# A change to a kernel

A Trainium2 kernel in raw Bass. Each change is traced through the code before it is run; then its result is given, and at the end why.

## The inputs

From the reference program:

~~~python
kernel_name = 'mk_conv_preact_d1_conv_nhwc768_28fe0a'
_drawn_inputs = setup_inputs
def setup_inputs(seed: int = 0):
    np.random.seed(seed)
    _w = jnp.asarray
    def _rec_inputs():
        import jax
        import jax.numpy as jnp
        _gk = jax.random.key(seed)
        x = -4.65e-05 + 0.9999 * jax.random.normal(jax.random.fold_in(_gk, 1), (16, 64, 64, 768), jnp.float32)
        return x
    x = _rec_inputs()
    def _L0_conv_setup():
        import jax, jax.numpy as jnp
        import numpy as np
        B, H, W, D, R, E, K = (16, 64, 64, 768, 16, 4, 3)
        def conv2d(x, w, b):
            y = jax.lax.conv_general_dilated(x, w, window_strides=(1, 1), padding='SAME', dimension_numbers=('NCHW', 'OIHW', 'NCHW'))
            return y + b[None, :, None, None]
        key = jax.random.key(seed)
        ks = jax.random.split(key, 6)
        return {'x': jax.random.normal(ks[0], (B, H, W, D), jnp.float32), 'conv1_w': jax.random.normal(ks[1], (R, D, 1, 1), jnp.float32) * 0.02, 'conv1_b': jnp.zeros((R,), jnp.float32), 'convl_w': jax.random.normal(ks[2], (R, R, K, K), jnp.float32) * 0.05, 'convl_b': jnp.zeros((R,), jnp.float32), 'conv2_w': jax.random.normal(ks[3], (D, R, 1, 1), jnp.float32) * 0.05, 'conv2_b': jnp.zeros((D,), jnp.float32), 'H_w': jax.random.normal(ks[4], (E, R), jnp.float32) * 0.1, 'H_b': jnp.zeros((E,), jnp.float32)}
    _L0_conv_all = _L0_conv_setup()
    _L0_conv_in = {k: v for k, v in _L0_conv_all.items() if k in ('conv1_w', 'conv1_b', 'convl_w', 'convl_b', 'conv2_w', 'conv2_b', 'H_w', 'H_b', )}
    del _L0_conv_all
    return {
        "x": x,
        "L0_conv_conv1_w": _L0_conv_in["conv1_w"],
        "L0_conv_conv1_b": _L0_conv_in["conv1_b"],
        "L0_conv_convl_w": _L0_conv_in["convl_w"],
        "L0_conv_convl_b": _L0_conv_in["convl_b"],
        "L0_conv_conv2_w": _L0_conv_in["conv2_w"],
        "L0_conv_conv2_b": _L0_conv_in["conv2_b"],
        "L0_conv_H_w": _L0_conv_in["H_w"],
        "L0_conv_H_b": _L0_conv_in["H_b"],
    }
def setup_inputs(seed=0):
    import zlib
    import numpy as np
    out = dict(_drawn_inputs(seed))
    spreads = {'L0_conv_conv1_b': (0.0, 0.372),
     'L0_conv_convl_b': (0.0, 0.283),
     'L0_conv_conv2_b': (0.0, 0.1),
     'L0_conv_H_b': (0.0, 0.8)}
    factors = {'L0_conv_H_w': 8.0}
    for name, (base, spread) in spreads.items():
        noise = np.random.default_rng([zlib.crc32(name.encode()), seed]).standard_normal(out[name].shape)
        drawn = base * np.exp(spread * noise) if base else spread * noise
        out[name] = jnp.asarray(drawn.astype(out[name].dtype))
    for name, factor in factors.items():
        out[name] = (out[name] * factor).astype(out[name].dtype)
    return out
~~~

## The kernel

This version passes the check below. Parts that the changes do not touch are left out, as marked.

~~~python
from contextlib import ExitStack
import concourse.bass as bass
from concourse import mybir
F32 = mybir.dt.float32
F32R = mybir.dt.float32r
ALU = mybir.AluOpType
ACT = mybir.ActivationFunctionType
AX = mybir.AxisListType
P = 128
B, HH, WW, D = 16, 64, 64, 768
R, E = 16, 4
G = 32
CG = D // G
KB = D // P
NH = P // R
NB = HH // NH
PIX = NB * WW
QN = 4
TILES = HH * WW // P
SPS = TILES // QN
CHUNKS = SPS // 2
SLOTS = 12
LOW = 8
# ... lines 24 to 31 stand in the diff
UP, HERE, DOWN, FROM_ABOVE, FROM_BELOW, TOP, BOTTOM = range(7)
MAT_ROW_TAP = [LEFT, MID, RIGHT, LEFT, RIGHT, LEFT_EDGE, RIGHT_EDGE]
SAME, ABOVE, BELOW, FIRST, LAST = range(5)
MAT_MASK = [SAME, SAME, SAME, ABOVE, BELOW, FIRST, LAST]
def resize_taps():
    coef = []
    for e in range(E):
# ... lines 39 to 41 left out
        for d in (-1, 0, 1):
            inner = {-1: 0.0, 0: 0.0, 1: 0.0}
            first = last = 0.0
            for k in sampled:
                at = (k + d + 0.5) / f - 0.5
# ... lines 47 to 61 left out
def column_ranges(ax):
    return {LEFT: (slice(1, WW), slice(0, WW - 1)), MID: (slice(0, WW), slice(0, WW)),
            RIGHT: (slice(0, WW - 1), slice(1, WW)), LEFT_EDGE: (slice(0, 1), slice(0, 1)),
            RIGHT_EDGE: (slice(WW - 1, WW), slice(WW - 1, WW))}[ax]
def blk_ranges(m):
    return {UP: (slice(1, NB), slice(0, NB - 1)), HERE: (slice(0, NB), slice(0, NB)),
# ... lines 68 to 74 stand in the diff
    out_v = out.rearrange(slots_of, q=QN, p=2, j=4, bb=2)
    coef = resize_taps()
    ctx = ExitStack()
    scratch = ExitStack()
    with ctx:
        def sb(name, shape, dt=F32, stack=ctx):
            return stack.enter_context(nc.sbuf_tensor(name, shape, dt))
        def sem(name):
            return ctx.enter_context(nc.semaphore(name))
# ... lines 84 to 95 stand in the diff
        w1T = sb("w1T", [P, KB, R], stack=scratch)
# ... lines 97 to 123 stand in the diff
        all_one = sb("all_one", [P, P], F32R)
        w2_raw = sb("w2_raw", [P, KB, R])
        row_kind = sb("row_kind", [P, 4])
        w2_rep = sb("w2_rep", [P, KB, P])
# ... lines 128 to 134 stand in the diff
        add_ps = flat_ps[:, 0:2, 0:D]
        spread_ps = flat_ps[:, 2, :].rearrange("p (n c) -> p n c", n=2)
        img_v = img_ps[:, :].rearrange("p (k w) -> p k w", w=WW)
# ... lines 138 to 152 stand in the diff
        projected = sem("projected")
        moments_summed = sem("moments_summed")
        variance_ready = sem("variance_ready")
        deviation_ready = sem("deviation_ready")
        w1_ready = sem("w1_ready")
        xc_copied = sem("xc_copied")
        vector_step = sem("vector_step")
        pool_step = sem("pool_step")
        logits_done = sem("logits_done")
        logits_max = sem("logits_max")
# ... lines 163 to 175 stand in the diff
        lo_ready = sem("lo_ready")
        spread_done = sem("spread_done")
        es4_ready = sem("es4_ready")
        expanded = sem("expanded")
        added = sem("added")
        stored = [sem(f"stored{n}") for n in range(LOW)]
        block = ctx.enter_context(nc.Block())
        @block.sync
        def _(sp):
            def load(sample, i, n):
                p, j = slot_place(i)
                sp.dma_start(slot(n), x_v[sample, p, j]).then_inc(loaded[n], 16)
            def load_sample(loop, turn, first):
                for i in range(SPS):
                    at = SPS * turn + i
                    if not (first and at < SLOTS):
                        if i % 2 == 0:
# ... lines 193 to 199 stand in the diff
            with sp.Fori(1, LOOPS) as loop:
                for turn in range(TURNS):
                    load_sample(loop, turn, False)
            load_sample(LOOPS, 0, False)
            def store(order, sample, i):
                p, j = slot_place(i)
                sp.wait_ge(added, order * TILES + (i + 1) * QN)
                sp.dma_start(out_v[sample, p, j], slot(i)).then_inc(stored[i], 16)
            def reload(order, sample, i):
                sp.wait_ge(stored[i], order * 16 + 16)
# ... lines 210 to 222 left out
            for i in range(SPS):
                sp.wait_ge(stored[i], 16 * B)
        @block.gpsimd
        def _(pool):
            done = [0]
            def link(ins):
# ... lines 229 to 299 stand in the diff
                            xT_ps[:, buf, q, half * P:(half + 1) * P],
                            slot((SPS * turn + 2 * c + half) % SLOTS)[:, q, k * P:(k + 1) * P], ident[:, :])
                last.then_inc(transposed, 1)
            def project_step(loop, turn, step):
                c, k = divmod(step, KB)
                n = turn * STEPS + step
                pe.wait_ge(xT_copied, loop * (TURNS * STEPS) + n + 1)
                for q in range(QN):
                    last = nc.tensor.matmul(
                        img_ps[32 * q:32 * q + 32, 2 * P * (c // 2):2 * P * (c // 2 + 1)],
                        w1[:, k, c % 2, :], xT[:, n % XT, q, :],
# ... lines 311 to 321 stand in the diff
                pe.wait_ge(w1_ready, loop * TURNS + turn + 1)
                for step in range(STEPS):
                    ahead = step + LEAD
                    if ahead < STEPS:
                        transpose_step(loop, turn, ahead)
                    elif more:
                        if turn + 1 < TURNS:
                            transpose_step(loop, turn + 1, ahead - STEPS)
                        else:
                            transpose_step(loop + 1, 0, ahead - STEPS)
                    project_step(loop, turn, step)
            for step in range(LEAD):
                transpose_step(0, 0, step)
            project_sample(0, 0, True)
            project_sample(0, 1, True)
            project_sample(0, 2, True)
            with pe.Fori(1, LOOPS) as loop:
# ... lines 339 to 355 stand in the diff
                        img_v[:, blk_out, col_out], band[:, m, ax].rearrange("p h r -> p (h r)"),
                        xc_v[:, order, blk_in, col_in],
                        start=((m, ax) == CONV[0]), stop=((m, ax) == CONV[-1]))
                return last
            def spread_sample(order):
                pe.wait_ge(hi_ready, order + 1)
                pe.wait_ge(lo_ready, order + 1)
                for q in range(QN):
                    if q >= 2:
                        pe.wait_ge(es4_ready, order * QN + q - 1)
# ... lines 366 to 368 left out
            def expand_slot(order, i):
                p, j = slot_place(i)
                for q in range(QN):
                    n = i * QN + q
                    if i == 0:
                        pe.wait_ge(es4_ready, order * QN + q + 1)
                    if not (isinstance(order, int) and order == 0 and n < 2):
                        pe.wait_ge(added, order * TILES + n - 1)
                    for part in (slice(0, 512), slice(512, D)):
                        nc.tensor.matmul(add_ps[:, n % 2, part], all_one[:, :], b2[:, part], start=True, stop=False)
                        last = nc.tensor.matmul(add_ps[:, n % 2, part], es4[:, q, j * P:(j + 1) * P], w2[:, p, part],
                                                start=False, stop=True)
                    last.then_inc(expanded, 1)
            def expand_sample(order, following):
# ... lines 383 to 397 stand in the diff
                spread_sample(order)
                expand_sample(order, order + 1)
            spread_sample(B - 1)
# ... lines 401 to 430 stand in the diff
                act.wait_ge(conv_done, order + 1)
                nc.scalar.activation(es_hi[:, :], img_ps[:, :], ACT.Identity,
                                     bias=bias_es[:, bass.ds(order, 1)]).then_inc(hi_ready, 1)
                for q in range(QN):
                    act.wait_ge(spread_done, order * QN + q + 1)
                    nc.scalar.copy(es4[:, q, :], spread_ps[:, q % 2, :]).then_inc(es4_ready, 1)
# ... lines 437 to 440 left out
        def _(dve):
            done = [0]
            base = [0]
            def link(ins):
                done[0] += 1
                ins.then_inc(vector_step, 1)
                dve.wait_ge(vector_step, base[0] + done[0])
            dve.wait_ge(consts_ready, 1)
# ... lines 449 to 455 stand in the diff
                    for a in range(NT):
                        fresh = True
                        for d in range(3):
                            c = coef[e][d][a]
                            if c == 0.0:
                                continue
                            if fresh:
                                link(nc.vector.tensor_scalar(rows_of[:, a], wl[:, d], c, None, ALU.mult))
                            else:
                                link(nc.vector.scalar_tensor_tensor(rows_of[:, a], wl[:, d], c, rows_of[:, a],
                                                                    ALU.mult, ALU.add))
                            fresh = False
                        if fresh:
                            link(nc.vector.memset(rows_of[:, a], 0.0))
                    for a in range(NT):
                        fresh = True
                        into = experts[:, e, :, a, :]
                        for d in range(3):
                            c = coef[e][d][a]
                            if c == 0.0:
                                continue
                            if fresh:
                                link(nc.vector.tensor_scalar(into, rows_of[:, :, d, :], c, None, ALU.mult))
                            else:
                                link(nc.vector.scalar_tensor_tensor(into, rows_of[:, :, d, :], c, into,
                                                                    ALU.mult, ALU.add))
# ... lines 482 to 508 stand in the diff
                                             AX.X, ALU.add))
                link(nc.vector.tensor_tensor(tmp, mean, mean, ALU.mult))
                link(nc.vector.tensor_tensor(var, mean_sq, tmp, ALU.subtract))
                nc.vector.tensor_scalar(var, var, 0.0, GN_EPS, ALU.max, ALU.add).then_inc(variance_ready, 1)
                dve.wait_ge(deviation_ready, loop * TURNS + turn + 1)
                link(nc.vector.reciprocal(inv, dev))
                link(nc.vector.tensor_tensor(tmp, inv, inv, ALU.mult))
                link(nc.vector.tensor_tensor(tmp, tmp, var, ALU.mult))
# ... lines 517 to 524 stand in the diff
                                                    accum_out=sums[:, 0:1]))
                link(nc.vector.tensor_tensor(bias_1[:, 1:2], bias_1[:, 0:1], sums[:, 0:1], ALU.subtract))
                for p in range(2):
                    ins = nc.vector.tensor_tensor(w1[:, :, p, p * R:(p + 1) * R], w1T[:, :, :],
                                                  of_channel[:, :].unsqueeze(2).broadcast_to([P, KB, R]), ALU.mult)
                ins.then_inc(w1_ready, 1)
            for turn in range(TURNS):
# ... lines 532 to 538 stand in the diff
                    take_stats(loop, turn)
                    fold_norm(loop, turn)
            assert done[0] - start == LINKS, done[0] - start
# ... lines 542 to 547 stand in the diff
            link(nc.vector.tensor_reduce(neg_max, logits, AX.X, ALU.max, negate=True))
            nc.vector.memset(rank, 0.0).then_inc(logits_max, 1)
            for j in range(E):
                dve.wait_ge(logits_max, 1)
# ... lines 552 to 561 left out
            nc.vector.tensor_tensor(gate_diag[:, :, :], gate_of.unsqueeze(1).broadcast_to([B, B, E]),
                                    ident[0:B, 0:B].unsqueeze(2).broadcast_to([B, B, E]), ALU.mult).then_inc(gate_rows, 1)
            dve.wait_ge(gates_spread, 1)
            table = misc_ps[:, 64:64 + B * E].rearrange("p (e b) -> p b e", e=E)
            whole = float(P * CHUNKS * 2)
            nc.vector.tensor_scalar(gates[:, 0, :], table[:, B - 1, :], whole, None, ALU.mult)
            link(nc.vector.tensor_scalar(gates[:, 1:B, :], table[:, 0:B - 1, :], whole, None, ALU.mult))
# ... lines 569 to 620 stand in the diff
                    uses = -(-(B * SPS - i) // SLOTS)
                    dve.wait_ge(loaded[i], (order + uses) * 16)
                    for q in range(QN):
                        n = i * QN + q
# ... lines 625 to 638 stand in the diff
def kernel(**inputs):
    import numpy as np
    import concourse.bacc as bacc
# ... lines 642 to 653 left out
~~~

## The check

Each version is built for the chip and then run in the instruction-level simulator with its race detector on. The run must end, and the outputs must be finite and agree with the reference within bounds. A version can fail by a data race, a semaphore race, a deadlock, NaN or inf, wrong values, a read of memory that it has not written, or a refusal by the build. The simulator fills memory that was never written with NaN and refuses most reads of bytes that still belong to an earlier tile.

## Change 1, to the kernel above

~~~diff
--- before.py
+++ after.py
@@ -24,8 +24,12 @@
 TURNS = 3
 LOOPS = (B - 1) // TURNS
 STEPS = CHUNKS * KB
-XT = 3
-LEAD = 3
+XT_PS = 3
+XT = 6
+LEAD = KB
+BATCHES = [(0, 2), (2, 1), (3, 1)]
+MOMENT_OPS = 2
+FOLD_OPS = 13
 GN_EPS = 1e-5
 LEFT, MID, RIGHT, LEFT_EDGE, RIGHT_EDGE = range(5)
 NT = 5
@@ -68,7 +72,8 @@
             DOWN: (slice(0, NB - 1), slice(1, NB)), FROM_ABOVE: (slice(0, 1), slice(NB - 1, NB)),
             FROM_BELOW: (slice(NB - 1, NB), slice(0, 1)), TOP: (slice(0, 1), slice(0, 1)),
             BOTTOM: (slice(NB - 1, NB), slice(NB - 1, NB))}[m]
-CONV = [(HERE, MID)] + [(m, a) for m in range(7) for a in range(NT) if (m, a) != (HERE, MID)]
+MAT_ORDER = [HERE, UP, DOWN, FROM_ABOVE, FROM_BELOW, TOP, BOTTOM]
+CONV = [(m, a) for m in MAT_ORDER for a in (MID, LEFT, RIGHT, LEFT_EDGE, RIGHT_EDGE)]
 def program(nc, x, conv1_w, conv1_b, convl_w, convl_b, conv2_w, conv2_b, H_w, H_b, out):
     slots_of = "b (q p j bb) w c -> b p j (bb w) q c"
     x_v = x.rearrange(slots_of, q=QN, p=2, j=4, bb=2)
@@ -84,12 +89,7 @@
         x_low = sb("x_low", [P, LOW, QN, D])
         xc = sb("xc", [P, B, PIX])
         ident = sb("ident", [P, P])
-        masks = sb("masks", [P, 5, NH, R])
-        experts = sb("experts", [P, E, NT, NT, R])
         pooled = sb("pooled", [P, B])
-        gates = sb("gates", [P, B, E])
-        bias_l = sb("bias_l", [P, 1])
-        bias_es = sb("bias_es", [P, B])
         small = sb("small", [P, 2, G])
         x_high = sb("x_high", [P, SLOTS - LOW, QN, D], stack=scratch)
         xT = sb("xT", [P, XT, QN, 2 * P], stack=scratch)
@@ -97,27 +97,27 @@
         w1 = sb("w1", [P, KB, 2, 2 * R], stack=scratch)
         group_sum = sb("group_sum", [P, G], stack=scratch)
         group_of = sb("group_of", [P, KB, G], stack=scratch)
-        stats = sb("stats", [P, CHUNKS, G, 6], stack=scratch)
-        moments = sb("moments", [P, CHUNKS, 2, G, 2], stack=scratch)
+        stats = sb("stats", [P, G, 6], stack=scratch)
+        moments = sb("moments", [P, len(BATCHES), 2, G, 2], stack=scratch)
         ones = sb("ones", [P, P], stack=scratch)
         norm = sb("norm", [P, 6, G], stack=scratch)
-        picked = sb("picked", [P, KB, G], stack=scratch)
         of_channel = sb("of_channel", [P, KB], stack=scratch)
         bias_1 = sb("bias_1", [P, 2], stack=scratch)
         sums = sb("sums", [P, 2], stack=scratch)
-        gate_w = sb("gate_w", [P, E], stack=scratch)
-        gate_b = sb("gate_b", [R, E], stack=scratch)
-        w1_rep, other = (x_high[:, SLOTS - LOW - 1, i, :] for i in range(2))
-        wl_raw = other[:, 0:R * 9].rearrange("p (o k) -> p o k", k=9)
-        rows_of = other[:, R * 9:R * 9 + NT * 3 * R].rearrange("p (a d o) -> p a d o", a=NT, d=3)
-        gate = x_high[0:B, 0, 0, 0:8 * E].rearrange("b (i e) -> b i e", i=8)
-        gate_diag = x_high[0:B, 0, 1, 0:B * E].rearrange("b (s e) -> b s e", s=B)
+        picked = stats[:, :, :].rearrange("p g t -> p (g t)").rearrange("p (k g) -> p k g", k=KB)
+        w1_rep = x_high[:, SLOTS - LOW - 1, 0, :]
+        gate = xT[0:B, 0, 0, 0:8 * E].rearrange("b (i e) -> b i e", i=8)
+        gate_diag = xT[0:B, 1, 0, 0:B * E].rearrange("b (s e) -> b s e", s=B)
         scratch.close()
-        taps = sb("taps", [P, NT, NT, R])
-        band = sb("band", [P, 7, NT, NH, R])
-        es_hi = sb("es_hi", [P, PIX], F32R)
-        es_lo = sb("es_lo", [P, PIX], F32R)
-        es4 = sb("es4", [P, QN, PIX], F32R)
+        masks = sb("masks", [P, 5, NH, R])
+        experts = sb("experts", [P, E, NT, NT, R])
+        gates = sb("gates", [P, B, E])
+        bias_l = sb("bias_l", [P, 1])
+        bias_es = sb("bias_es", [P, B])
+        gate_w = sb("gate_w", [P, E])
+        gate_b = sb("gate_b", [R, E])
+        wl_raw = sb("wl_raw", [P, R, 9])
+        rows_of = sb("rows_of", [P, NT, 3, R])
         spread = sb("spread", [P, QN, 2, P], F32R)
         w2 = sb("w2", [P, 2, D], F32R)
         b2 = sb("b2", [P, D], F32R)
@@ -128,7 +128,12 @@
         w2_hi = sb("w2_hi", [P, D], F32R)
         w2_lo = sb("w2_lo", [P, D])
         b2_raw = sb("b2_raw", [P, D])
-        xT_ps = ctx.enter_context(nc.psum_tensor("xT_ps", [P, XT, QN, 2 * P], F32))
+        taps = sb("taps", [P, NT, NT, R])
+        es_hi = sb("es_hi", [P, PIX], F32R)
+        es_lo = sb("es_lo", [P, PIX], F32R)
+        band = sb("band", [P, 7, NT, NH, R])
+        es4 = sb("es4", [P, QN, PIX], F32R)
+        xT_ps = ctx.enter_context(nc.psum_tensor("xT_ps", [P, XT_PS, QN, 2 * P], F32))
         img_ps = ctx.enter_context(nc.psum_tensor("img_ps", [P, PIX], F32))
         misc_ps = ctx.enter_context(nc.psum_tensor("misc_ps", [P, 512], F32))
         flat_ps = xT_ps[:, :, :, :].rearrange("p n q c -> p n (q c)")
@@ -138,15 +143,14 @@
         xc_v = xc[:, :, :].rearrange("p b (k w) -> p b k w", w=WW)
         def slot(n):
             return x_low[:, n] if n < LOW else x_high[:, n - LOW]
-        def chunk(n):
-            half = x_low[:, n:n + 2] if n < LOW else x_high[:, n - LOW:n - LOW + 2]
-            return half.rearrange("p s q c -> p (s q) c")
+        def tiles_of(n, count):
+            part = x_low[:, n:n + count] if n < LOW else x_high[:, n - LOW:n - LOW + count]
+            return part.rearrange("p s q c -> p (s q) c")
         loaded = [sem(f"loaded{n}") for n in range(SLOTS)]
         weights_in = sem("weights_in")
         consts_ready = sem("consts_ready")
-        weights_ready = sem("weights_ready")
+        w1_laid_out = sem("w1_laid_out")
         w1_in_psum = sem("w1_in_psum")
-        raw_used = sem("raw_used")
         stats_taken = sem("stats_taken")
         transposed = sem("transposed")
         xT_copied = sem("xT_copied")
@@ -163,13 +167,14 @@
         logits_exp = sem("logits_exp")
         gates_spread = sem("gates_spread")
         gate_rows = sem("gate_rows")
+        masks_ready = sem("masks_ready")
+        bias_zero = sem("bias_zero")
+        late_weights_in = sem("late_weights_in")
         gates_ready = sem("gates_ready")
-        w2_in = sem("w2_in")
         w2_replicated = sem("w2_replicated")
         w2_transposed = sem("w2_transposed")
         w2_ready = sem("w2_ready")
         high_free = sem("high_free")
-        taps_ready = sem("taps_ready")
         band_ready = sem("band_ready")
         conv_done = sem("conv_done")
         hi_ready = sem("hi_ready")
@@ -193,7 +198,7 @@
                             last = (at - SLOTS) // 2 + 1
                             sp.wait_ge(transposed, loop * (TURNS * STEPS) + last * KB)
                     if first and at == SLOTS - 1:
-                        sp.wait_ge(raw_used, 1)
+                        sp.wait_ge(w1_laid_out, 1)
                     load(loop * TURNS + turn, i, at % SLOTS)
             for turn in range(TURNS):
                 load_sample(0, turn, True)
@@ -229,71 +234,45 @@
                 done[0] += 1
                 ins.then_inc(pool_step, 1)
                 pool.wait_ge(pool_step, done[0])
-            wl_v = convl_w.rearrange("o i y x -> i o (y x)")
-            w1_v = conv1_w.rearrange("r c y x -> r (c y x)")
-            for h in range(NH):
-                rows = slice(R * h, R * h + R)
-                pool.dma_start(w1_rep[rows, :], w1_v).then_inc(weights_in, 16)
-                pool.dma_start(wl_raw[rows, :, :], wl_v).then_inc(weights_in, 16)
-                pool.dma_start(bias_l[rows, :], convl_b.unsqueeze(1)).then_inc(weights_in, 16)
-                pool.dma_start(bias_1[rows, 0:1], conv1_b.unsqueeze(1)).then_inc(weights_in, 16)
-                pool.dma_start(gate_w[rows, :], H_w.rearrange("e r -> r e"),
-                               allow_slow_non_contiguous=True).then_inc(weights_in, 16)
-            pool.dma_start(gate_b[:, :], H_b.partition_broadcast(R)).then_inc(weights_in, 16)
+            def keep_where(tile, base, pattern, per_partition):
+                link(nc.gpsimd.affine_select(out=tile, in_=tile, compare_op=ALU.is_ge, fill=0.0, base=base,
+                                             pattern=pattern, channel_multiplier=per_partition))
             link(nc.gpsimd.memset(ident[:, :], 0.0))
             link(nc.gpsimd.affine_select(out=ident[:, :], in_=ident[:, :], compare_op=ALU.not_equal, fill=1.0,
                                          base=0, pattern=[[-1, P]], channel_multiplier=1))
             link(nc.gpsimd.memset(group_of[:, :, :], 1.0))
-            link(nc.gpsimd.affine_select(out=group_of[:, :, :], in_=group_of[:, :, :], compare_op=ALU.is_ge, fill=0.0,
-                                         base=0, pattern=[[P, KB], [-CG, G]], channel_multiplier=1))
-            link(nc.gpsimd.affine_select(out=group_of[:, :, :], in_=group_of[:, :, :], compare_op=ALU.is_ge, fill=0.0,
-                                         base=CG - 1, pattern=[[-P, KB], [CG, G]], channel_multiplier=-1))
-            link(nc.gpsimd.memset(masks[:, :, :, :], 1.0))
-            for kind, shift in ((SAME, 0), (ABOVE, -1), (BELOW, 1), (FIRST, 0), (LAST, 0)):
-                m = masks[:, kind]
-                link(nc.gpsimd.affine_select(out=m, in_=m, compare_op=ALU.is_ge, fill=0.0, base=-R * shift,
-                                             pattern=[[-R, NH], [0, R]], channel_multiplier=1))
-                link(nc.gpsimd.affine_select(out=m, in_=m, compare_op=ALU.is_ge, fill=0.0, base=R * shift + R - 1,
-                                             pattern=[[R, NH], [0, R]], channel_multiplier=-1))
-            link(nc.gpsimd.memset(masks[:, FIRST, 1:NH], 0.0))
-            link(nc.gpsimd.memset(masks[:, LAST, 0:NH - 1], 0.0))
+            keep_where(group_of[:, :, :], 0, [[P, KB], [-CG, G]], 1)
+            keep_where(group_of[:, :, :], CG - 1, [[-P, KB], [CG, G]], -1)
             link(nc.gpsimd.memset(ones[:, :], 1.0 / (P * CHUNKS * 2)))
             nc.gpsimd.memset(w1[:, :, :, :], 0.0).then_inc(consts_ready, 1)
             pool.wait_ge(high_free, 1)
-            pool.dma_start(w2_raw[:, :, :], conv2_w.rearrange("(k c) r y x -> c k (r y x)", k=KB)).then_inc(w2_in, 16)
-            link(nc.gpsimd.memset(b2_raw[:, :], 0.0))
-            for row in (0, 32):
-                pool.dma_start(b2_raw[row:row + 1, :], conv2_b.unsqueeze(0)).then_inc(w2_in, 16)
-            def bands(order):
-                pool.wait_ge(taps_ready, order + 1)
-                for m in range(7):
-                    full = [P, NT, NH, R]
-                    ins = nc.gpsimd.tensor_tensor(
-                        out=band[:, m], in0=taps[:, MAT_ROW_TAP[m]].unsqueeze(2).broadcast_to(full),
-                        in1=masks[:, MAT_MASK[m]].unsqueeze(1).broadcast_to(full), op=ALU.mult)
-                ins.then_inc(band_ready, 1)
-            bands(0)
-            with pool.Fori(0, B - 1) as order:
-                pool.wait_ge(conv_done, order + 1)
-                bands(order + 1)
+            nc.gpsimd.memset(b2_raw[:, :], 0.0).then_inc(bias_zero, 1)
+            link(nc.gpsimd.memset(masks[:, :, :, :], 1.0))
+            for kind, shift in ((SAME, 0), (ABOVE, -1), (BELOW, 1), (FIRST, 0), (LAST, 0)):
+                keep_where(masks[:, kind], -R * shift, [[-R, NH], [0, R]], 1)
+                keep_where(masks[:, kind], R * shift + R - 1, [[R, NH], [0, R]], -1)
+            link(nc.gpsimd.memset(masks[:, FIRST, 1:NH], 0.0))
+            nc.gpsimd.memset(masks[:, LAST, 0:NH - 1], 0.0).then_inc(masks_ready, 1)
         @block.tensor
         def _(pe):
             pe.wait_ge(consts_ready, 1)
-            pe.wait_ge(weights_in, (5 * NH + 1) * 16)
+            pe.wait_ge(weights_in, 2 * NH * 16)
             for k in range(KB):
                 last = nc.tensor.transpose(flat_ps[:, 0, k * P:(k + 1) * P], w1_rep[:, k * P:(k + 1) * P], ident[:, :])
             last.then_inc(w1_in_psum, 1)
-            pe.wait_ge(weights_ready, 1)
+            pe.wait_ge(w1_laid_out, 1)
             def transpose_step(loop, turn, step):
                 c, k = divmod(step, KB)
                 n = turn * STEPS + step
-                buf = n % XT
+                buf = n % XT_PS
                 if k == 0:
                     for s in (2 * c, 2 * c + 1):
                         at = SPS * turn + s
                         pe.wait_ge(loaded[at % SLOTS], loop * 32 + (at // SLOTS + 1) * 16)
-                if not (isinstance(loop, int) and loop == 0 and n < XT):
-                    pe.wait_ge(xT_copied, loop * (TURNS * STEPS) + n - XT + 1)
+                if not (isinstance(loop, int) and loop == 0 and n < XT_PS):
+                    pe.wait_ge(xT_copied, loop * (TURNS * STEPS) + n - XT_PS + 1)
+                if step == KB - 1:
+                    pe.wait_ge(stats_taken, (loop * TURNS + turn) * len(BATCHES) + 1)
                 for q in range(QN):
                     for half in range(2):
                         last = nc.tensor.transpose(
@@ -311,11 +290,12 @@
                         start=(c % 2 == 0 and k == 0), stop=(c % 2 == 1 and k == KB - 1))
                 last.then_inc(projected, 1)
             def sum_moments(loop, turn):
-                for c in range(CHUNKS):
-                    pe.wait_ge(stats_taken, loop * (TURNS * CHUNKS) + turn * CHUNKS + c + 1)
+                count = len(BATCHES)
+                for i in range(count):
+                    pe.wait_ge(stats_taken, loop * (TURNS * count) + turn * count + i + 1)
                     last = nc.tensor.matmul(misc_ps[:, 0:4 * G], ones[:, :],
-                                            moments[:, c].rearrange("p m g t -> p (m g t)"),
-                                            start=(c == 0), stop=(c == CHUNKS - 1))
+                                            moments[:, i].rearrange("p m g t -> p (m g t)"),
+                                            start=(i == 0), stop=(i == count - 1))
                 last.then_inc(moments_summed, 1)
             def project_sample(loop, turn, more):
                 sum_moments(loop, turn)
@@ -339,17 +319,19 @@
                 for turn in range(TURNS):
                     project_sample(loop, turn, True)
             project_sample(LOOPS, 0, False)
+            pe.wait_ge(w2_replicated, 1)
             pe.wait_ge(xc_copied, B)
+            for k in range(KB):
+                last = nc.tensor.transpose(flat_ps[:, 0, k * P:(k + 1) * P], w2_rep[:, k, :], ident[:, :])
+            last.then_inc(w2_transposed, 1)
             nc.tensor.matmul(misc_ps[0:B, 0:E], pooled[:, :], gate_w[:, :], start=True, stop=True).then_inc(logits_done, 1)
             pe.wait_ge(gate_rows, 1)
             nc.tensor.matmul(misc_ps[:, 64:64 + B * E], ones[0:B, :], gate_diag[:, :, :].rearrange("p b e -> p (b e)"),
                              start=True, stop=True).then_inc(gates_spread, 1)
-            pe.wait_ge(w2_replicated, 1)
-            for k in range(KB):
-                last = nc.tensor.transpose(flat_ps[:, 0, k * P:(k + 1) * P], w2_rep[:, k, :], ident[:, :])
-            last.then_inc(w2_transposed, 1)
             def conv_part(order, part):
                 for m, ax in part:
+                    if ax == MID:
+                        pe.wait_ge(band_ready, order * 7 + MAT_ORDER.index(m) + 1)
                     blk_out, blk_in = blk_ranges(m)
                     col_out, col_in = column_ranges(ax)
                     last = nc.tensor.matmul(
@@ -383,15 +365,12 @@
                 for i in range(SPS):
                     expand_slot(order, i)
                     if following is not None and 3 <= i < 7:
-                        if i == 3:
-                            pe.wait_ge(band_ready, order + 2)
                         share = -(-len(CONV) // 4)
                         last = conv_part(following, CONV[(i - 3) * share:(i - 2) * share])
                         if i == 6:
                             last.then_inc(conv_done, 1)
+            conv_part(0, CONV).then_inc(conv_done, 1)
             pe.wait_ge(w2_ready, 1)
-            pe.wait_ge(band_ready, 1)
-            conv_part(0, CONV).then_inc(conv_done, 1)
             spread_sample(0)
             expand_sample(0, 1)
             with pe.Fori(1, B - 1) as order:
@@ -401,30 +380,58 @@
             expand_sample(B - 1, None)
         @block.scalar
         def _(act):
-            def project_sample(loop, turn):
-                for step in range(STEPS):
-                    n = turn * STEPS + step
-                    act.wait_ge(transposed, loop * (TURNS * STEPS) + n + 1)
-                    if not (isinstance(loop, int) and loop == 0 and n < XT):
-                        act.wait_ge(projected, loop * (TURNS * STEPS) + n - XT + 1)
-                    nc.scalar.copy(xT[:, n % XT], xT_ps[:, n % XT]).then_inc(xT_copied, 1)
-                    if step == LEAD - 1:
-                        act.wait_ge(variance_ready, loop * TURNS + turn + 1)
-                        nc.scalar.activation(norm[:, 1, :], norm[:, 0, :], ACT.Sqrt).then_inc(deviation_ready, 1)
+            w1_v = conv1_w.rearrange("r c y x -> r (c y x)")
+            for h in range(NH):
+                rows = slice(R * h, R * h + R)
+                act.dma_start(w1_rep[rows, :], w1_v).then_inc(weights_in, 16)
+                act.dma_start(bias_1[rows, 0:1], conv1_b.unsqueeze(1)).then_inc(weights_in, 16)
+            def late_weights():
+                act.wait_ge(bias_zero, 1)
+                for row in (0, 32):
+                    act.dma_start(b2_raw[row:row + 1, :], conv2_b.unsqueeze(0)).then_inc(late_weights_in, 16)
+                act.dma_start(w2_raw[:, :, :], conv2_w.rearrange("(k c) r y x -> c k (r y x)", k=KB)
+                              ).then_inc(late_weights_in, 16)
+                act.dma_start(gate_b[:, :], H_b.partition_broadcast(R)).then_inc(late_weights_in, 16)
+                for h in range(NH):
+                    rows = slice(R * h, R * h + R)
+                    act.dma_start(wl_raw[rows, :, :], convl_w.rearrange("o i y x -> i o (y x)")
+                                  ).then_inc(late_weights_in, 16)
+                    act.dma_start(bias_l[rows, :], convl_b.unsqueeze(1)).then_inc(late_weights_in, 16)
+                    act.dma_start(gate_w[rows, :], H_w.rearrange("e r -> r e"),
+                                  allow_slow_non_contiguous=True).then_inc(late_weights_in, 16)
+            def copy_step(loop, turn, step):
+                n = turn * STEPS + step
+                act.wait_ge(transposed, loop * (TURNS * STEPS) + n + 1)
+                if not (isinstance(loop, int) and loop == 0 and n < XT):
+                    act.wait_ge(projected, loop * (TURNS * STEPS) + n - XT + 1)
+                nc.scalar.copy(xT[:, n % XT], xT_ps[:, n % XT_PS]).then_inc(xT_copied, 1)
+            def deviation(loop, turn):
+                act.wait_ge(variance_ready, loop * TURNS + turn + 1)
+                nc.scalar.activation(norm[:, 1, :], norm[:, 0, :], ACT.Sqrt).then_inc(deviation_ready, 1)
+            def copy_image(loop, turn, sample, at):
                 act.wait_ge(projected, loop * (TURNS * STEPS) + (turn + 1) * STEPS)
-                if isinstance(loop, int) and loop == LOOPS:
-                    sample, at = B - 1, 0
-                else:
-                    sample, at = loop * TURNS + turn, loop * TURNS + turn + 1
                 nc.scalar.activation(xc[:, at, :], img_ps[:, :], ACT.Identity, bias=bias_1[:, 1:2],
-                                     accum_out=pooled[:, bass.ds(sample, 1)] if not isinstance(sample, int)
-                                     else pooled[:, sample:sample + 1]).then_inc(xc_copied, 1)
+                                     accum_out=pooled[:, bass.ds(sample, 1)]).then_inc(xc_copied, 1)
+            def copy_sample(loop, turn):
+                for step in range(LEAD, STEPS):
+                    copy_step(loop, turn, step)
+                following = (loop, turn + 1) if turn + 1 < TURNS else (loop + 1, 0)
+                for step in range(LEAD):
+                    copy_step(*following, step)
+                copy_image(loop, turn, loop * TURNS + turn, loop * TURNS + turn + 1)
+                deviation(*following)
+            for step in range(LEAD):
+                copy_step(0, 0, step)
+            deviation(0, 0)
             for turn in range(TURNS):
-                project_sample(0, turn)
+                copy_sample(0, turn)
             with act.Fori(1, LOOPS) as loop:
                 for turn in range(TURNS):
-                    project_sample(loop, turn)
-            project_sample(LOOPS, 0)
+                    copy_sample(loop, turn)
+            late_weights()
+            for step in range(LEAD, STEPS):
+                copy_step(LOOPS, 0, step)
+            copy_image(LOOPS, 0, B - 1, 0)
             act.wait_ge(logits_max, 1)
             nc.scalar.activation(gate[:, 3, :], gate[:, 0, :], ACT.Exp, bias=gate[:, 2, 0:1]).then_inc(logits_exp, 1)
             def split_sample(order):
@@ -449,7 +456,7 @@
             dve.wait_ge(w1_in_psum, 1)
             nc.vector.tensor_copy(w1T[:, :, :], flat_ps[:, 0, 0:D].rearrange("p (k m) -> p k m", k=KB)[:, :, 0:R])
             link(nc.vector.tensor_reduce(group_sum[:, :], w1_rep.rearrange("p (g c) -> p g c", g=G), AX.X, ALU.add))
-            nc.vector.memset(sums[:, :], 0.0).then_inc(weights_ready, 1)
+            nc.vector.memset(sums[:, :], 0.0).then_inc(w1_laid_out, 1)
             def expert_taps():
                 wl = wl_raw[:, :, :].rearrange("p o (y x) -> p y x o", y=3)
                 for e in range(E):
@@ -482,27 +489,28 @@
                             fresh = False
                         if fresh:
                             link(nc.vector.memset(into, 0.0))
-            expert_taps()
-            nc.vector.memset(bias_1[:, 1:2], 0.0).then_inc(raw_used, 1)
             mean, mean_sq = small[:, 0, :], small[:, 1, :]
             var, dev, inv, tmp = (norm[:, i, :] for i in range(4))
             rs, rs_mean = norm[:, 4, :], norm[:, 5, :]
             def take_stats(loop, turn):
-                for c in range(CHUNKS):
-                    for s in (2 * c, 2 * c + 1):
-                        at = SPS * turn + s
-                        dve.wait_ge(loaded[at % SLOTS], loop * 32 + (at // SLOTS + 1) * 16)
-                    tiles = chunk((SPS * turn + 2 * c) % SLOTS)
+                for i, (c, count) in enumerate(BATCHES):
+                    at = SPS * turn + 2 * c
+                    for s in range(at, at + 2 * count):
+                        dve.wait_ge(loaded[s % SLOTS], loop * 32 + (s // SLOTS + 1) * 16)
+                    tiles = tiles_of(at % SLOTS, 2 * count)
                     for g in range(G):
-                        ins = nc.vector.bn_stats(stats[:, c, g, :], tiles[:, :, g * CG:(g + 1) * CG])
-                    if c == 0 and not (isinstance(loop, int) and loop == 0 and turn == 0):
+                        ins = nc.vector.bn_stats(stats[:, g, :], tiles[:, :, g * CG:(g + 1) * CG])
+                    link(ins)
+                    if i == 0 and not (isinstance(loop, int) and loop == 0 and turn == 0):
                         dve.wait_ge(moments_summed, loop * TURNS + turn)
-                    link(ins)
-                    by_half = stats[:, c].rearrange("p g (t s) -> p g t s", t=2)
-                    nc.vector.tensor_copy(moments[:, c, 0], by_half[:, :, :, 1])
-                    link(nc.vector.tensor_tensor(moments[:, c, 1], by_half[:, :, :, 1], by_half[:, :, :, 1], ALU.mult))
-                    nc.vector.scalar_tensor_tensor(moments[:, c, 1], by_half[:, :, :, 2], 1.0 / (2 * QN * CG // 2),
-                                                   moments[:, c, 1], ALU.mult, ALU.add).then_inc(stats_taken, 1)
+                    by_half = stats[:, :, :].rearrange("p g (t s) -> p g t s", t=2)
+                    half_mean, half_m2 = by_half[:, :, :, 1], by_half[:, :, :, 2]
+                    nc.vector.tensor_scalar(moments[:, i, 0], half_mean, float(count), None, ALU.mult)
+                    link(nc.vector.scalar_tensor_tensor(moments[:, i, 1], half_mean, float(count), half_mean,
+                                                        ALU.mult, ALU.mult))
+                    nc.vector.scalar_tensor_tensor(moments[:, i, 1], half_m2, 1.0 / (QN * CG),
+                                                   moments[:, i, 1], ALU.mult, ALU.add).then_inc(stats_taken, 1)
+                    dve.wait_ge(stats_taken, (loop * TURNS + turn) * len(BATCHES) + i + 1)
             def fold_norm(loop, turn):
                 dve.wait_ge(moments_summed, loop * TURNS + turn + 1)
                 link(nc.vector.tensor_reduce(small[:, :, :], misc_ps[:, 0:4 * G].rearrange("p (m g t) -> p m g t", m=2, t=2),
@@ -517,8 +525,8 @@
                 link(nc.vector.tensor_scalar(tmp, tmp, -0.5, 1.5, ALU.mult, ALU.add))
                 link(nc.vector.tensor_tensor(rs, inv, tmp, ALU.mult))
                 link(nc.vector.tensor_tensor(rs_mean, rs, mean, ALU.mult))
-                link(nc.vector.tensor_tensor(picked[:, :, :], rs.unsqueeze(1).broadcast_to([P, KB, G]), group_of[:, :, :], ALU.mult))
-                link(nc.vector.tensor_reduce(of_channel[:, :], picked[:, :, :], AX.X, ALU.add))
+                link(nc.vector.tensor_tensor(picked, rs.unsqueeze(1).broadcast_to([P, KB, G]), group_of[:, :, :], ALU.mult))
+                link(nc.vector.tensor_reduce(of_channel[:, :], picked, AX.X, ALU.add))
                 if not (isinstance(loop, int) and loop == 0 and turn == 0):
                     dve.wait_ge(xc_copied, loop * TURNS + turn)
                 link(nc.vector.scalar_tensor_tensor(tmp, rs_mean, 1.0, group_sum[:, :], ALU.mult, ALU.mult,
@@ -532,7 +540,7 @@
                 take_stats(0, turn)
                 fold_norm(0, turn)
             start = done[0]
-            LINKS = TURNS * (2 * CHUNKS + 13)
+            LINKS = TURNS * (MOMENT_OPS * len(BATCHES) + FOLD_OPS)
             with dve.Fori(1, LOOPS) as loop:
                 base[0] = (loop - 1) * LINKS
                 for turn in range(TURNS):
@@ -542,6 +550,24 @@
             base[0] = (LOOPS - 2) * LINKS
             take_stats(LOOPS, 0)
             fold_norm(LOOPS, 0)
+            nc.vector.memset(small[:, 0, 0:1], 0.0).then_inc(high_free, 1)
+            dve.wait_ge(late_weights_in, (4 + 3 * NH) * 16)
+            nc.vector.tensor_copy(w2_rep[:, :, :].rearrange("p k (n r) -> p k n r", n=NH),
+                                  w2_raw[:, :, :].unsqueeze(2).broadcast_to([P, KB, NH, R])).then_inc(w2_replicated, 1)
+            nc.vector.memset(all_one[:, :].bitcast(F32), 1.0)
+            link(nc.vector.memset(spread[:, :, :, :].bitcast(F32), 0.0))
+            for q in range(QN):
+                own = ident[:, 2 * R * q:2 * R * (q + 1)]
+                for part in range(4):
+                    nc.vector.tensor_copy(spread[:, q, part // 2, 2 * R * part:2 * R * (part + 1)], own)
+            link(nc.vector.tensor_copy(b2[:, :], b2_raw[:, :]))
+            nc.vector.tensor_tensor(b2[32:64, :], b2_raw[32:64, :], b2[32:64, :].bitcast(F32), ALU.subtract)
+            expert_taps()
+            dve.wait_ge(masks_ready, 1)
+            for p in range(2):
+                for part in range(2):
+                    link(nc.vector.tensor_tensor(row_kind[:, 2 * p + part:2 * p + part + 1],
+                                                 masks[:, SAME, 2 * part + p, 0:1], masks[:, SAME, 4 + 2 * part + p, 0:1], ALU.add))
             logits, rank, neg_max, expo, gate_of = gate[:, 0, :], gate[:, 1, :], gate[:, 2, 0:1], gate[:, 3, :], gate[:, 4, :]
             dve.wait_ge(logits_done, 1)
             link(nc.vector.scalar_tensor_tensor(logits, misc_ps[0:B, 0:E], 1.0 / (HH * WW), gate_b[:, :], ALU.mult, ALU.add))
@@ -569,52 +595,40 @@
             link(nc.vector.tensor_reduce(bias_es[:, :], gates[:, :, :], AX.X, ALU.add))
             link(nc.vector.tensor_scalar(bias_es[:, :], bias_es[:, :], bias_l[:, 0:1], None, ALU.mult))
             nc.vector.memset(small[:, 0, 0:1], 0.0).then_inc(gates_ready, 1)
-            nc.vector.memset(small[:, 0, 1:2], 0.0).then_inc(high_free, 1)
-            dve.wait_ge(w2_in, 3 * 16)
-            full = [P, KB, NH, R]
-            nc.vector.tensor_copy(w2_rep[:, :, :].rearrange("p k (n r) -> p k n r", n=NH),
-                                  w2_raw[:, :, :].unsqueeze(2).broadcast_to(full)).then_inc(w2_replicated, 1)
-            for p in range(2):
-                for part in range(2):
-                    link(nc.vector.tensor_tensor(row_kind[:, 2 * p + part:2 * p + part + 1],
-                                                 masks[:, SAME, 2 * part + p, 0:1], masks[:, SAME, 4 + 2 * part + p, 0:1], ALU.add))
-            nc.vector.memset(all_one[:, :].bitcast(F32), 1.0)
-            link(nc.vector.memset(spread[:, :, :, :].bitcast(F32), 0.0))
-            for q in range(QN):
-                own = ident[:, 2 * R * q:2 * R * (q + 1)]
-                for part in range(4):
-                    nc.vector.tensor_copy(spread[:, q, part // 2, 2 * R * part:2 * R * (part + 1)], own)
+            def make_bands(order):
+                flat = "p a x r -> p (a x r)"
+                all_e = taps[:, :, :, :].rearrange(flat)
+                for e in range(E):
+                    g, of_e = gates[:, order, e:e + 1], experts[:, e].rearrange(flat)
+                    if e == 0:
+                        link(nc.vector.tensor_scalar(all_e, of_e, g, None, ALU.mult))
+                    else:
+                        link(nc.vector.scalar_tensor_tensor(all_e, of_e, g, all_e, ALU.mult, ALU.add))
+                for m in MAT_ORDER:
+                    full = [P, NT, NH, R]
+                    nc.vector.tensor_tensor(band[:, m], taps[:, MAT_ROW_TAP[m]].unsqueeze(2).broadcast_to(full),
+                                            masks[:, MAT_MASK[m]].unsqueeze(1).broadcast_to(full),
+                                            ALU.mult).then_inc(band_ready, 1)
+            make_bands(0)
             dve.wait_ge(w2_transposed, 1)
             link(nc.vector.tensor_copy(w2_hi[:, :], flat_ps[:, 0, 0:D]))
             link(nc.vector.tensor_tensor(w2_lo[:, :], flat_ps[:, 0, 0:D], w2_hi[:, :].bitcast(F32), ALU.subtract))
             w2_part = w2_rep[:, :, :].rearrange("p k m -> p (k m)")
             for p in range(2):
                 link(nc.vector.tensor_scalar(w2_part, w2_lo[:, :], row_kind[:, 2 * p + 1:2 * p + 2], None, ALU.mult))
-                link(nc.vector.scalar_tensor_tensor(w2[:, p, :], w2_hi[:, :].bitcast(F32), row_kind[:, 2 * p:2 * p + 1],
-                                                    w2_part, ALU.mult, ALU.add))
-            link(nc.vector.tensor_copy(b2[:, :], b2_raw[:, :]))
-            nc.vector.tensor_tensor(b2[32:64, :], b2_raw[32:64, :], b2[32:64, :].bitcast(F32),
-                                    ALU.subtract).then_inc(w2_ready, 1)
-            def gated_taps(order):
-                for e in range(E):
-                    g = gates[:, order, e:e + 1]
-                    flat = "p a x r -> p (a x r)"
-                    of_e, all_e = experts[:, e].rearrange(flat), taps[:, :, :, :].rearrange(flat)
-                    if e == 0:
-                        ins = nc.vector.tensor_scalar(all_e, of_e, g, None, ALU.mult)
-                    else:
-                        ins = nc.vector.scalar_tensor_tensor(all_e, of_e, g, all_e, ALU.mult, ALU.add)
-                    if e < E - 1:
-                        link(ins)
-                ins.then_inc(taps_ready, 1)
+                ins = nc.vector.scalar_tensor_tensor(w2[:, p, :], w2_hi[:, :].bitcast(F32), row_kind[:, 2 * p:2 * p + 1],
+                                                     w2_part, ALU.mult, ALU.add)
+                if p == 0:
+                    link(ins)
+            ins.then_inc(w2_ready, 1)
             def low_half(order):
                 dve.wait_ge(hi_ready, order + 1)
                 nc.vector.scalar_tensor_tensor(es_lo[:, :], img_ps[:, :], bias_es[:, bass.ds(order, 1)],
                                                es_hi[:, :].bitcast(F32), ALU.add, ALU.subtract).then_inc(lo_ready, 1)
             def add_sample(order, more):
                 if more:
-                    dve.wait_ge(band_ready, order + 1)
-                    gated_taps(order + 1)
+                    dve.wait_ge(conv_done, order + 1)
+                    make_bands(order + 1)
                 for i in range(SPS):
                     if more and i == SPS - 1:
                         low_half(order + 1)
@@ -625,14 +639,13 @@
                         dve.wait_ge(expanded, order * TILES + n + 1)
                         nc.vector.tensor_tensor(slot(i)[:, q, :], slot(i)[:, q, :], add_ps[:, n % 2, :],
                                                 ALU.add).then_inc(added, 1)
-            gated_taps(0)
             low_half(0)
             start, before = done[0], base[0]
             with dve.Fori(0, B - 1) as order:
-                base[0] = before + order * (E - 1)
+                base[0] = before + order * E
                 add_sample(order, True)
-            assert done[0] - start == E - 1
-            base[0] = before + (B - 2) * (E - 1)
+            assert done[0] - start == E
+            base[0] = before + (B - 2) * E
             add_sample(B - 1, False)
 _INPUTS = ["x", "L0_conv_conv1_w", "L0_conv_conv1_b", "L0_conv_convl_w", "L0_conv_convl_b",
            "L0_conv_conv2_w", "L0_conv_conv2_b", "L0_conv_H_w", "L0_conv_H_b"]
~~~

### Trace

1. Hunks in order.
   - Constants: `XT_PS = 3`, `XT = 6`, `LEAD = KB` (6), `BATCHES`, link counts.
   - `CONV` is grouped by `MAT_ORDER`, MID first.
   - SBUF: masks, experts, gates, biases, `wl_raw` and `rows_of` move after `scratch.close()`. `stats` and `moments` shrink. `picked` views `stats`; `gate` and `gate_diag` view `xT`. `taps`, `es_hi`, `es_lo`, `band`, `es4` come last.
   - Semaphores: `w1_laid_out`, `masks_ready`, `bias_zero`, `late_weights_in` come in; `raw_used`, `weights_ready`, `w2_in`, `taps_ready` go.
   - Pool: no DMA and no bands; masks come after `high_free`.
   - PE: three PSUM buffers, a `stats_taken` wait at step 5, w2 transposes earlier, a `band_ready` wait per matrix.
   - ACT: weight DMAs, six steps copied ahead, image copy, then deviation.
   - DVE: batched statistics, late expert taps, `make_bands`, new link counts.

2. Space, in bytes per partition. Lasting tensors: `x_low` 98304, `xc` 32768, `ident` 512, `pooled` 64, `small` 256, giving 131904. Scratch: `x_high` 49152, `xT` 24576, `w1T` 384, `w1` 1536, `group_sum` 128, `group_of` 768, `stats` 768, `moments` 1536, `ones` 512, `norm` 768, then 24 + 8 + 8. The total is 212072, or 212128 if the small ones round up to 32. The Trainium skill's SBUF page leaves about 208 KiB after the descriptor scratch. It fits with about 700 to spare.

3. Which scratch bytes do the late tensors cover? Offsets from the start of `x_high`: masks end at 2560, experts 8960, gates 9216, `rows_of` about 10.9K, `spread` about 15K, `w2` 21.1K, `b2` 24.2K, `w2_rep` 28.1K, `b2_raw` 37.4K, `taps` 39.0K, `es_lo` 43.1K. All lie below 49152. `band` (17920) ends near 61.0K and `es4` near 69.2K, inside `xT` (up to 73728). `ones`, `w1`, `moments` and `norm` are untouched.

4. Is `x_high` idle at `high_free`? Sample 15 uses slots 0..7. The last `fold_norm(LOOPS, 0)` waits `moments_summed` 16, a matmul issued after every transpose of sample 14. Matmuls complete in order, and DVE has already taken its own stats. Pool waits `high_free` and ACT's DMAs wait `bias_zero`, so all later writers are ordered.

5. `gate` sits in `xT[0]`, `gate_diag` in `xT[1]`, and `band` overlays both. DVE writes `gate` after `logits_done`, which follows all projection reads. The bands are written after `dve.wait_ge(gates_spread, 1)`, after PE has read `gate_diag`. ACT's Exp was ordered by `logits_max`; its return wait on `logits_exp` is in lines left out, but Exp reads and writes only `gate`.

6. DMA counts. `weights_in`: two per h, 2·8·16 = 256, matching PE. `late_weights_in`: 2 + 1 + 1 + 24 = 28, matching `(4 + 3 * NH) * 16`. Only totals are waited for, so partial increments cannot mislead. `gate_w` is read by PE behind `w2_replicated`, which DVE raises after that total. `gate_b`, `bias_l` and `wl_raw` are read by DVE after it. `w1_rep` against the load of slot 11: `sp.wait_ge(w1_laid_out, 1)`.

7. Can a load overwrite a slot that DVE still reads? SP waits only on `transposed`. With `LEAD = 6`, chunk 0 is transposed before `sum_moments`. Step 5 has `pe.wait_ge(stats_taken, (loop * TURNS + turn) * len(BATCHES) + 1)`, and batch 0 covers slots 0..3 of the sample. Chunks 1..3 start at step 6, issued after `sum_moments` has waited for all three batches. So `transposed` reaching `last * KB` implies the stats were taken. For at = 0 of a later loop, last = -5 gives loop·72 − 30, the end of the seventh chunk of the previous loop: the right use.

8. Does that wait deadlock? Sample 0: PE stops at step 5 for batch 0, which needs slots 0..3 and `w1_laid_out`, both free. Sample 1: its step 5 is issued at project step 23 of sample 0, past `w1_ready` 1, so DVE has finished `fold_norm(0)` and takes stats next. The last, from (4, 2), waits for 46 of 48.

9. Transpose and copy rings. PE transpose 6 waits `xT_copied` 4; ACT has copied six. ACT copy 6 waits `projected` 1, given after transpose 6. Copy 29 waits `projected` 24 and `transposed` 30, both reached in sample 0's last step. Then comes the image copy, then deviation for sample 1, whose variance needs only `stats_taken` and PE's sum. `fold_norm(1)` then waits `xc_copied` 1, already raised. 72 is divisible by 3 and 6, so indices continue across loops. `img_ps` is overwritten only after `w1_ready`, which implies that `xc_copied`.

10. `late_weights` stops ACT before sample 15's copies 6 to 23. It needs `high_free`, hence `fold_norm(5,0)`: deviation and image (4,2) were already issued by ACT, and PE's sum precedes its dependence on new copies. No cycle.

11. Statistics. A double batch reads 16·24 = 384 elements, 192 per half: 2·mean² + 2·M2/192 = 2·mean² + M2/96. A single has 96 per half: mean² + M2/96. Weights 2+1+1 = 4 match `ones`. Ranges: turn 1 begins at slots 8..11, turn 2 at 4..7; later batches at 4, 6 / 0, 2 / 8, 10. None straddles slot 8 or 12. Reusing `stats` is closed by the self wait on `stats_taken`; `picked` (6·32 = 192 elements) is written after it and read through links.

12. Links: 2·3 + 13 = 19 per turn, asserted. In `make_bands`, E = 4 links per order; `before + order * E` and `(B - 2) * E` agree with 15 trips. Links in `expert_taps` are straight-line.

13. Bands. `taps` is complete by link before the multiplies. DVE rewrites `band` after `conv_done` order+1, raised by the convolution of `order`, which waited all seven increments. PE's waits, order·7 + 1..7, follow the order of writing. The shapes [P, 5, 8, 16] are those Pool multiplied, and all operands are in SBUF. The first matmul, (HERE, MID), covers all of `img_ps`; 35 entries in shares of 9 cover all.

14. Final-phase progress. `conv_part(0)` needs the bands, which need `gates_spread`, issued earlier on PE. `w2_ready` needs `w2_transposed`, earlier still. In `expand_sample(order)`, PE needs bands order+1, made at the head of DVE's `add_sample(order)`, whose `conv_done` wait was already met via `hi_ready`. DVE reads flat banks 0–1 while PE writes image bank 6: no shared bank. The w2 transposes follow the last `xT_ps` copies by `xc_copied` B.

15. Initialisation. The removed `bias_1[:, 1:2]` memset is replaced by the subtract in `fold_norm` before ACT reads it. `masks` are read after `masks_ready`. `b2_raw` is zeroed, then its rows loaded, before `b2` is copied. ACT's `bias_es` read follows `conv_done`, which follows bands and gates.

16. Weighing: no fault follows from the printed lines. The riskiest new access is the early reload of a slot whose chunk was transposed before the moments were summed, closed by the `stats_taken` wait at `step == KB - 1`. Next is the `band` overlay of `xT`, closed by `gates_spread`. The left-out lines and the thin space margin carry the remaining doubt. The forecast is that the version will pass.

Verdict before the run: it passes the check (chance of passing: 88 in 100).

### Result

The version passed the check.

## Why change 1 passed

A near version failed with a data race:

~~~text
RaceCondition: Single-core race (core 0)
WRITE(x_low) without proper synchronization with prior op READ(x_low) which is DVE instruction #4, but this WRITE is only synchronized with DVE instructions through #3. The current op is SDMA packets on HWDGE queue of SP (qSPDynamicHW) engines 0,1,2,3,4,5,6,7,8,9,10,11,12,13,14,15 (#12 on engine 0).
Prior Instruction I-4800 : DVE BNStats wait:S[loaded3]>=16 out=[dt.float32@stats_set:[[192, 128], [1, 6]]] in=[dt.float32@x_low_set:[[24576, 128], [768, 16], [1, 24]]] 
[cut]
~~~

From that version to this one (the hunks that bear on the fault; 4 others are left out):

~~~diff
--- before.py
+++ after.py
@@ -274,4 +272,6 @@
                 if not (isinstance(loop, int) and loop == 0 and n < XT_PS):
                     pe.wait_ge(xT_copied, loop * (TURNS * STEPS) + n - XT_PS + 1)
+                if step == KB - 1:
+                    pe.wait_ge(stats_taken, (loop * TURNS + turn) * len(BATCHES) + 1)
                 for q in range(QN):
                     for half in range(2):
~~~

The rotation of x slots could most easily have broken. For its thirteenth load, `at = 12`, SP refills slot 0 after `sp.wait_ge(transposed, ...)` with `last = 1`, that is 6. It waits on no count from DVE. With `LEAD = KB`, PE transposes all six steps of chunk 0 before `sum_moments`, so those transposes alone do not prove that `bn_stats` has read the slot.

The near version lacked `pe.wait_ge(stats_taken, (loop * TURNS + turn) * len(BATCHES) + 1)` at `step == KB - 1`. Its message names I-4800, a BNStats waiting on `loaded3` with `[768, 16]`: sixteen tiles, so slots 0 to 3 of batch 0. The racing write is an SP DMA into `x_low`, ordered with DVE only through #3. The message does not print that write's slot; the reload of slot 0 after `transposed` 6 is likely.

In this version the increment that makes `transposed` 6 comes from a transpose issued after `stats_taken` 1, and DVE raises that only after the linked `bn_stats` of batch 0. Chunks 1 to 3 are transposed from step 6 on, behind `sum_moments`, which waits for all three batches. The deciding rule, from the code and the message, is that a DMA refill must be ordered after every engine's read of the slot.

On a chip. No chip run of this version is shown, and a pass in the simulator leaves that open.

The trace in hindsight. The forecast was right. Step 7 decided it: it carried the `stats_taken` wait through `transposed` to SP's reload, and step 8 showed that the wait cannot lock up (46 of 48 at the end). One detail of step 14 is false: `add_ps` is `flat_ps[:, 0:2, 0:D]`, and each index of `flat_ps` there spans 1024 fp32, which is two 2 KiB banks, so DVE reads in banks 0 to 3 and not 0 to 1. The conclusion stands, since `xT_ps` fills six banks and `img_ps` lies outside them. The conclusions of the other steps hold. The space total of 212072 bytes, or 212128 rounded, the 28 late DMAs, 19 links a turn and 35 convolution entries all recount. The pass settles the doubt about the thin space margin for this build. Step 5 left the return wait on `logits_exp` to lines not printed; the pass shows no race there in the simulator.

To carry over. When transposes are moved ahead of the point where PE waited for another engine's reads, check that the semaphore which frees the input slot still implies those reads, for the first chunk issued early as well as for the later ones.
